# Router softmax in the attention phase: per-batch softmax regrouped into batches of four, with logits held in `sm_all`

A Trainium2 kernel in raw Bass, reviewed for correctness before it was run.

## The reference

~~~python
import numpy as np
import jax
import jax.numpy as jnp
def _softmax(x, axis=-1):
    return jax.nn.softmax(x, axis=axis)
def _gelu(x):
    return jax.nn.gelu(x, approximate=True)
def _silu(x):
    return jax.nn.silu(x)
def _sigmoid(x):
    return jax.nn.sigmoid(x)
def _layernorm(x, axis=-1, eps=1e-05):
    m = jnp.mean(x, axis=axis, keepdims=True)
    v = jnp.var(x, axis=axis, keepdims=True)
    return (x - m) / jnp.sqrt(v + eps)
def _scatter_add(tgt, idx, src, axis=0):
    return tgt.at[idx].add(src)
def _segment_sum(src, seg, n):
    return jax.ops.segment_sum(src, seg, n)
kernel_name = 'mk_flamingo_gated_d1_seqx_r2_5c27f4'
def setup_inputs(seed: int=0):
    np.random.seed(seed)
    _w = jnp.asarray
    def _rec_inputs():
        import jax
        import jax.numpy as jnp
        _rk = jax.random.key(seed)
        x = -0.0005207 + 1.001 * jax.random.normal(jax.random.fold_in(_rk, 1), (32, 512, 512), jnp.float32)
        _lenS = 512 - jax.random.randint(jax.random.fold_in(_rk, 7), (32,), 0, max(1, 512 // 4) + 1, jnp.int32)
        _lenS2 = 512 - jax.random.randint(jax.random.fold_in(_rk, 8), (32,), 0, max(1, 512 // 4) + 1, jnp.int32)
        _ctx_1024P = jax.random.normal(jax.random.fold_in(_rk, 11), (32, 16, 512), jnp.float32)
        _ctx_1024c = jax.random.dirichlet(jax.random.fold_in(_rk, 511), 0.3 * jnp.ones((16,), jnp.float32), (32, 512))
        _ctx_1024t = jnp.einsum('bsk,bkd->bsd', _ctx_1024c, _ctx_1024P)
        _ctx_1024t = _ctx_1024t * jax.lax.rsqrt(jnp.mean(jnp.square(_ctx_1024t)) + 1e-12) * 0.953939
        ctx_1024 = -0.000514642 + 1.00011 * (_ctx_1024t + 0.3 * jax.random.normal(jax.random.fold_in(_rk, 611), (32, 512, 512), jnp.float32))
        _g = jax.random.normal(jax.random.fold_in(_rk, 9001), (2, 1), jnp.float32)
        _g = jnp.sign(_g) * jnp.maximum(jnp.abs(_g), 1.0) + (_g == 0) * 1.0
        g_xattn = _g[0]
        g_ffn = _g[1]
        return (x, ctx_1024, g_xattn, g_ffn)
    x, ctx_1024, g_xattn, g_ffn = _rec_inputs()
    def _L0_xattn_setup():
        import jax, jax.numpy as jnp
        import numpy as np
        B, S, E, NH = (1, 1024, 512, 8)
        DH = E // NH
        EPS = 1e-06
        LN_EPS = 1e-05
        key = jax.random.key(seed)
        ks = jax.random.split(key, 8)
        q = jax.random.normal(ks[0], (B, S, E), dtype=jnp.float32)
        k = jax.random.normal(ks[1], (B, S, E), dtype=jnp.float32)
        v = jax.random.normal(ks[2], (B, S, E), dtype=jnp.float32)
        scale = 1.0 / np.sqrt(3 * E)
        igate_w = jax.random.normal(ks[3], (NH, 3 * E), dtype=jnp.float32) * scale
        igate_b = jax.random.normal(ks[4], (NH,), dtype=jnp.float32) * 0.1
        fgate_w = jax.random.normal(ks[5], (NH, 3 * E), dtype=jnp.float32) * scale
        fgate_b = jnp.linspace(3.0, 6.0, NH, dtype=jnp.float32)
        out_w = 1.0 + 0.1 * jax.random.normal(ks[6], (E,), dtype=jnp.float32)
        return {'q': q, 'k': k, 'v': v, 'igate_w': igate_w, 'igate_b': igate_b, 'fgate_w': fgate_w, 'fgate_b': fgate_b, 'out_w': out_w}
    _L0_xattn_all = _L0_xattn_setup()
    _L0_xattn_in = {k: v for k, v in _L0_xattn_all.items() if k in ('igate_w', 'igate_b', 'fgate_w', 'fgate_b', 'out_w')}
    del _L0_xattn_all
    def _L0_ffn_setup():
        import jax, jax.numpy as jnp
        import numpy as np
        B, S, H = (4, 1024, 512)
        E = 8
        GS = 2
        NG = E // GS
        F = int(H * 4 * (2.0 / 3.0))
        key = jax.random.key(seed)
        ks = jax.random.split(key, 7)
        sc_h = 1.0 / np.sqrt(H)
        sc_f = 1.0 / np.sqrt(F)
        return {'x': jax.random.normal(ks[0], (B, S, H), dtype=jnp.float32), 'Wr': jax.random.normal(ks[1], (H, E), dtype=jnp.float32) * sc_h, 'br': jnp.zeros((E,), dtype=jnp.float32), 'W_up': jax.random.normal(ks[2], (NG, H, F), dtype=jnp.float32) * sc_h, 'b_up': jax.random.normal(ks[3], (NG, F), dtype=jnp.float32) * 0.01, 'W_down': jax.random.normal(ks[4], (E, F, H), dtype=jnp.float32) * sc_f, 'b_down': jax.random.normal(ks[5], (E, H), dtype=jnp.float32) * 0.01}
    _L0_ffn_all = _L0_ffn_setup()
    _L0_ffn_in = {k: v for k, v in _L0_ffn_all.items() if k in ('Wr', 'br', 'W_up', 'b_up', 'W_down', 'b_down')}
    del _L0_ffn_all
    return {'x': x, 'ctx_1024': ctx_1024, 'g_xattn': g_xattn, 'g_ffn': g_ffn, 'L0_xattn_igate_w': _L0_xattn_in['igate_w'], 'L0_xattn_igate_b': _L0_xattn_in['igate_b'], 'L0_xattn_fgate_w': _L0_xattn_in['fgate_w'], 'L0_xattn_fgate_b': _L0_xattn_in['fgate_b'], 'L0_xattn_out_w': _L0_xattn_in['out_w'], 'L0_ffn_Wr': _L0_ffn_in['Wr'], 'L0_ffn_br': _L0_ffn_in['br'], 'L0_ffn_W_up': _L0_ffn_in['W_up'], 'L0_ffn_b_up': _L0_ffn_in['b_up'], 'L0_ffn_W_down': _L0_ffn_in['W_down'], 'L0_ffn_b_down': _L0_ffn_in['b_down']}
def reference(x, ctx_1024, g_xattn, g_ffn, L0_xattn_igate_w, L0_xattn_igate_b, L0_xattn_fgate_w, L0_xattn_fgate_b, L0_xattn_out_w, L0_ffn_Wr, L0_ffn_br, L0_ffn_W_up, L0_ffn_b_up, L0_ffn_W_down, L0_ffn_b_down):
    import jax
    import jax.numpy as jnp
    def _L0_xattn_ref(q, k, v, igate_w, igate_b, fgate_w, fgate_b, out_w):
        import jax, jax.numpy as jnp
        import numpy as np
        B, S, E, NH = (1, 1024, 512, 8)
        DH = E // NH
        EPS = 1e-06
        LN_EPS = 1e-05
        Bq, Sq, Eq = q.shape
        nh = igate_b.shape[0]
        dh = Eq // nh
        gi = jnp.concatenate([q, k, v], axis=-1)
        ig = (gi @ igate_w.T + igate_b).transpose(0, 2, 1)
        fg = (gi @ fgate_w.T + fgate_b).transpose(0, 2, 1)
        qh = q.reshape(Bq, Sq, nh, dh).transpose(0, 2, 1, 3)
        kh = k.reshape(Bq, Sq, nh, dh).transpose(0, 2, 1, 3)
        vh = v.reshape(Bq, Sq, nh, dh).transpose(0, 2, 1, 3)
        log_f = jax.nn.log_sigmoid(fg)
        cs = jnp.cumsum(log_f, axis=-1)
        diff = cs[..., :, None] - cs[..., None, :]
        mask = jnp.tril(jnp.ones((Sq, Sq), dtype=bool))
        log_fg_mat = jnp.where(mask, diff, -jnp.inf)
        log_D = log_fg_mat + ig[..., None, :]
        max_log_D = jnp.max(log_D, axis=-1, keepdims=True)
        D = jnp.exp(log_D - max_log_D)
        qk = jnp.einsum('bhsd,bhtd->bhst', qh, kh) / jnp.sqrt(jnp.float32(dh))
        C = qk * D
        normalizer = jnp.maximum(jnp.abs(C.sum(-1, keepdims=True)), jnp.exp(-max_log_D))
        h = jnp.einsum('bhst,bhtd->bhsd', C / (normalizer + EPS), vh)
        mean = h.mean(-1, keepdims=True)
        var = ((h - mean) ** 2).mean(-1, keepdims=True)
        hn = (h - mean) / jnp.sqrt(var + LN_EPS)
        hn = hn * out_w.reshape(nh, dh)[None, :, None, :]
        return hn.transpose(0, 2, 1, 3).reshape(Bq, Sq, Eq)
    def _L0_ffn_ref(x, Wr, br, W_up, b_up, W_down, b_down):
        import jax, jax.numpy as jnp
        import numpy as np
        B, S, H = (4, 1024, 512)
        E = 8
        GS = 2
        NG = E // GS
        F = int(H * 4 * (2.0 / 3.0))
        b, s, h = x.shape
        n_tok = b * s
        k = n_tok // E
        xf = x.reshape(n_tok, h)
        logits = xf @ Wr + br
        Sm = jax.nn.softmax(logits, axis=-1)
        G_t, idx_t = jax.lax.top_k(Sm.T, k)
        G = G_t.T
        idx = idx_t.T
        tokens = xf[idx]
        group = jnp.arange(E) // GS
        Wu = W_up[group]
        bu = b_up[group]
        mid = jax.nn.silu(jnp.einsum('keh,ehf->kef', tokens, Wu) + bu)
        out = jnp.einsum('kef,efh->keh', mid, W_down) + b_down
        y = jnp.zeros_like(xf).at[idx].add(G[..., None] * out)
        return y.reshape(b, s, h)
    x = x + jnp.tanh(g_xattn[0]) * _L0_xattn_ref(_layernorm(x, axis=-1), ctx_1024, ctx_1024, L0_xattn_igate_w, L0_xattn_igate_b, L0_xattn_fgate_w, L0_xattn_fgate_b, L0_xattn_out_w)
    x = x + jnp.tanh(g_ffn[0]) * _L0_ffn_ref(_layernorm(x, axis=-1), L0_ffn_Wr, L0_ffn_br, L0_ffn_W_up, L0_ffn_b_up, L0_ffn_W_down, L0_ffn_b_down)
    return x
_drawn_inputs = setup_inputs
def setup_inputs(seed=0):
    import zlib
    import numpy as np
    out = dict(_drawn_inputs(seed))
    spreads = {'L0_ffn_br': (0.0, 0.275)}
    factors = {'L0_xattn_igate_b': 64.0, 'L0_ffn_b_up': 35.449, 'L0_ffn_b_down': 21.532}
    for name, (base, spread) in spreads.items():
        noise = np.random.default_rng([zlib.crc32(name.encode()), seed]).standard_normal(out[name].shape)
        drawn = base * np.exp(spread * noise) if base else spread * noise
        out[name] = jnp.asarray(drawn.astype(out[name].dtype))
    for name, factor in factors.items():
        out[name] = (out[name] * factor).astype(out[name].dtype)
    return out
~~~

## The kernel before

This version passed the check below.

Parts that the change does not touch are left out, as marked.

~~~python
import numpy as np
import concourse.bass as bass
from concourse import mybir
from concourse.alu_op_type import AluOpType as ALU
from contextlib import ExitStack
FP32 = mybir.dt.float32
FP32R = mybir.dt.float32r
BF16 = mybir.dt.bfloat16
FP16 = mybir.dt.float16
U16 = mybir.dt.uint16
I32 = mybir.dt.int32
U32 = mybir.dt.uint32
ACT = mybir.ActivationFunctionType
AX = mybir.AxisListType
P = 128
E_DIM = 512
TILES = 4
SEQ = TILES * P
HEADS = 8
DH = E_DIM // HEADS
PAIRS = HEADS // 2
CH = E_DIM // P
VW = DH + 1
NEXP = 8
FDIM = int(E_DIM * 4 * (2.0 / 3.0))
FCH = -(-FDIM // P)
FLAST = FDIM - (FCH - 1) * P
SPARE = P - FLAST
LAID = 2 * FLAST - SPARE
XW = E_DIM + NEXP
QD = 32
LN_EPS = 1e-5
NORM_EPS = 1e-6
BIG = 1e30
XBUF = 5
VBUF = 2
CRING = 3
class Line:
    def __init__(self, sem):
        self.sem, self.n = sem, 0
    def inc(self, instruction, by=1):
        instruction.then_inc(self.sem, by)
        self.n += by
        return self.n
class Chain:
    def __init__(self, eng, sem):
        self.eng, self.line = eng, Line(sem)
    def __call__(self, instruction):
        self.eng.wait_ge(self.line.sem, self.line.inc(instruction))
def spread(ap, axis, n):
    ap = ap.unsqueeze(axis)
    return ap.to_broadcast([n if i == axis else s for i, s in enumerate(ap.shape)])
# ... lines 53 to 56 left out
def attention(nc, io, NB, dram, sm_all, tg, consts, stored, plan):
    x_v = io["x"].rearrange("b (j p) e -> b p j e", p=P)
    c_v = io["ctx"].rearrange("b (j p) e -> b p j e", p=P)
    k_v = io["ctxT"].rearrange("b (c p) s -> b p c s", p=P)
    out_v = io["out"].rearrange("b (j p) e -> b p j e", p=P)
    xf_v = dram["xf"].rearrange("(b j p) w -> b p j w", j=TILES, p=P)
    ident, identb, ones = consts["ident"], consts["identb"], consts["ones"]
    with ExitStack() as ctx:
        def sb(name, shape, dt=FP32):
            return ctx.enter_context(nc.sbuf_tensor(name, shape, dt))
        def pb(name, shape, dt=FP32):
            return ctx.enter_context(nc.psum_tensor(name, shape, dt))
        def sem(name):
            return ctx.enter_context(nc.semaphore(name))
# ... lines 71 to 78 left out
        C = sb("C", [P, CRING * 2, SEQ])
        qw = sb("qw", [P, 2, SEQ - P])
        uv = sb("uv", [P, TILES - 1, HEADS, VW])
        S = sb("S", [P, TILES - 1, PAIRS, VW])
# ... lines 83 to 96 left out
        Wr = sb("Wr", [P, CH, QD]); br = sb("br", [P, 1]); Wo = sb("Wo", [P, E_DIM])
        st = sb("st", [P, 2, TILES, 6]); mv = sb("mv", [P, 2, TILES, 2]); hs = sb("hs", [P, TILES * HEADS])
        vv = sb("vv", [P, (HEADS + 2) * TILES]); ll = sb("ll", [P, (HEADS + 2) * TILES]); rr = sb("rr", [P, (HEADS + 2) * TILES])
        tt = sb("tt", [P, (HEADS + 2) * TILES]); nn = sb("nn", [P, 2 * TILES])
        ssq = sb("ssq", [P, TILES * HEADS]); top = sb("top", [P, TILES * HEADS])
        N1, N2 = TILES * HEADS, TILES * HEADS + TILES
        lt = sb("lt", [P, TILES, NEXP]); mx = sb("mx", [P, TILES]); sx = sb("sx", [P, TILES]); ex = sb("ex", [P, TILES, NEXP])
        gwr = C[0:16, 0:3, :].rearrange("g n e -> g (n e)")
        heads = C[:, 4, 0:HEADS]
        T = [pb("T0", [P, SEQ]), pb("T1", [P, SEQ])]
        EX = pb("EX", [P, 2, SEQ])
        QK = pb("QK", [P, 2, SEQ])
        A = pb("A", [P, 2, TILES, P])
        names = ("tfull ta td clear ldw q lnv lnl gg rr xf1 xf2 gi gs ls cs xt xp nm nz xm into zx gx "
                 "ee dd qk cc af an sq sr x2 x2v lex smx hs vc uv "
                 "ldg rp x2t xf2v dchain achain pchain prep1 prep2 prep3").split()
        s = {n: sem("a_" + n) for n in names}
        s_xl = [[sem(f"a_xl{half}{i}") for i in range(XBUF)] for half in range(2)]
        s_xst, s_rows, s_probs = stored["x"], stored["rows"], stored["probs"]
        s_cd = [sem(f"a_cd{i}") for i in range(VBUF)]
        s_kt = [[sem(f"a_kt{half}{i}") for i in range(2)] for half in range(2)]
        def live(b):
            return 0 <= b < NB
        def iteration_fills(i):
            b1, b2, b5, b6 = i - 1, i - 2, i - 5, i - 6
            plan = [("qw", b2, 0, "dve", 0), ("q", b1, 0, "act", 1), ("q", b1, 1, "act", 2),
                    ("st", b2, 0, "act", 0), ("st", b2, 1, "dve", 3), ("st", b2, 2, "dve", 2), ("xfT", b5, 0, "act", 1),
                    ("qw", b2, 1, "dve", 0), ("scores", b2, 1, None, None), ("xfT", b5, 1, "act", 1),
                    ("xfT", b5, 2, "act", 0), ("q", b1, 2, "act", 2), ("q", b1, 3, "act", 1),
                    ("lt", b6, 0, "dve", 0), ("xfT", b5, 3, "act", 3),
                    ("qw", b2, 2, "dve", 1), ("scores", b2, 2, None, None), ("shift", b1, 0, "dve", 1), ("qw", b2, 3, "dve", 1),
                    ("gates", b1, 0, "dve", 0), ("lg", b5, 0, "act", 1), ("turn", b1, 0, "dve", 1)]
            if i >= NB + 2:
                free = [n for n in range(4) if n != {NB + 2: 0, NB + 3: 3, NB + 4: 2}[i]]
                plan = [("lt", b6, 0, "dve", 0)] if i == NB + 2 else []
                plan += [("xfT", b5, c, "act", free[c % 3]) for c in range(CH)]
                plan += [("lg", b5, 0, "act", free[1]), ("lt", b5, 0, "dve", {NB + 2: 3, NB + 3: 2, NB + 4: 3}[i])]
            return [f for f in plan if live(f[1])]
        banks = [T[0], T[1], QK[:, 0, :], QK[:, 1, :]]
        number, bank, freed, ahead, counts, latest, weighted, cleared = {}, {}, {}, {}, {"act": 0, "dve": 0}, {}, {}, {}
        for i in range(NB + 5):
            pair = 0
            for kind, b, k, who, side in iteration_fills(i):
# ... lines 140 to 151 left out
        def fill(pe, kind, b, k):
# ... lines 153 to 156 left out
            return bank[kind, b, k]
        def filled(eng, kind, b, k):
            wait_filled(eng, kind, b, k)
            return bank[kind, b, k]
# ... lines 161 to 164 left out
        def wait_x2(eng, b):
            eng.wait_ge(s["x2"], b + 1)
            if b == NB - 1:
                eng.wait_ge(s["x2v"], 1)
        def wait_rows(eng, b):
            eng.wait_ge(s["xf2"], b + 1)
            if b == NB - 1:
                eng.wait_ge(s["xf2v"], 1)
        def weigh_heads(step, eng, b, tiles):
            scale = rr[:, 0:N1].rearrange("p (j h) -> p j h", h=HEADS)
            for j in range(tiles.start, tiles.stop):
                n = nsb[:, b % 2, j, :, 0:DH]
                ins = eng.tensor_tensor(n, n, spread(scale[:, j, :], 2, DH), ALU.mult)
            step(ins)
        def weigh_columns(step, eng, b, tiles):
            for j in range(tiles.start, tiles.stop):
                n = nsb[:, b % 2, j, :, 0:DH]
# ... lines 182 to 186 left out
        with nc.Block() as block:
            @block.sync
            def _(sp):
# ... lines 190 to 192 left out
                def load_keys(b, half):
                    c = slice(half * CH // 2, (half + 1) * CH // 2)
                    if b >= 2:
                        sp.wait_ge(s["qk"], PAIRS * (b - 2) + (half + 1) * PAIRS // 2)
                    sp.dma_start(kT[:, b % 2, c, :], k_v[b][:, c, :]).then_inc(s_kt[half][b % 2], 16)
                def store_x2(b):
                    if 0 <= b < NB:
                        wait_x2(sp, b)
                        sp.dma_start(out_v[b], xs[:, b % XBUF, :, :]).then_inc(s_xst[b % XBUF], 16)
                def store_rows(b):
                    if 0 <= b < NB:
                        wait_rows(sp, b)
                        sp.dma_start(xf_v[b][:, :, 0:E_DIM], xfb[:, :, :]).then_inc(s_rows, 16)
                def store_probabilities(b):
                    if 0 <= b < NB:
                        sp.wait_ge(s["smx"], b + 1)
                        sp.dma_start(xf_v[b][:, :, E_DIM:XW], sm_all[:, b * TILES:(b + 1) * TILES, :]).then_inc(s_probs, 16)
                sp.dma_start(gwr[0:8, :], io["igw"]).then_inc(s["ldg"], 16)
                sp.dma_start(gwr[8:16, :], io["fgw"]).then_inc(s["ldg"], 16)
                load_x(0, 0)
                load_x(0, 1)
                sp.dma_start(kraw[:, 0, :, :], c_v[0]).then_inc(s_cd[0], 16)
                load_keys(0, 0)
                load_keys(0, 1)
                sp.wait_ge(s["clear"], 1)
                sp.dma_start(Wr[:, :, 0:NEXP], io["Wr"].rearrange("(c p) n -> p c n", p=P)).then_inc(s["ldw"], 16)
                sp.dma_start(Wo[:, :], io["outw"].partition_broadcast(P)).then_inc(s["ldw"], 16)
                for b in range(1, min(XBUF, NB)):
# ... lines 221 to 226 left out
                for i in range(NB + 2):
# ... lines 228 to 230 left out
                    if VBUF <= i < NB:
                        wait_filled(sp, "st", i - VBUF, TILES - 2)
                        sp.wait_ge(s["vc"], i - VBUF + 1)
                        sp.dma_start(kraw[:, i % VBUF, :, :], c_v[i]).then_inc(s_cd[i % VBUF], 16)
                    if 2 <= i < NB:
                        load_keys(i, 0)
                    store_rows(i - 5)
                    store_x2(i - 4)
                    store_probabilities(i - 7)
                    if XBUF <= i + 1 < NB:
                        sp.wait_ge(s_xst[(i + 1) % XBUF], 16 * ((i + 1) // XBUF))
                        sp.wait_ge(s["xf1"], i + 1 - XBUF + 1)
                        load_x(i + 1, 0)
                    if 2 <= i < NB:
                        load_keys(i, 1)
                store_rows(NB - 3)
                store_x2(NB - 2)
                store_probabilities(NB - 5)
                store_rows(NB - 2)
                store_x2(NB - 1)
                store_probabilities(NB - 4)
                store_rows(NB - 1)
                store_probabilities(NB - 3)
                store_probabilities(NB - 2)
                store_probabilities(NB - 1)
            @block.gpsimd
            def _(pool):
                step = Chain(pool, s["pchain"])
                for n in range(2):
                    step(pool.memset(vc[:, n, :, :, DH:VW], 1.0))
                def constants():
# ... lines 262 to 309 left out
                def centred_values(b):
                    pool.wait_ge(s_cd[b % VBUF], 16 * (b // VBUF + 1))
                    src = kraw[:, b % VBUF, :, :].rearrange("p j (h d) -> p j h d", d=DH)
                    if b >= 2:
                        pool.wait_ge(s["af"], PAIRS * (b - 1))
                    pool.wait_ge(s["hs"], b + 1)
                    step(pool.tensor_scalar(hs[:, :], hs[:, :], 1.0 / DH, None, ALU.mult))
                    for j in range(TILES):
                        ins = pool.tensor_tensor(vc[:, b % 2, j, :, 0:DH], src[:, j, :, :], spread(hs[:, j * HEADS:(j + 1) * HEADS], 2, DH), ALU.subtract)
                    ins.then_inc(s["vc"], 1)
                    pool.wait_ge(s["vc"], b + 1)
                def weigh_v(b):
                    wait_taken(pool, "turn", b, 0)
                    if b >= 1:
                        wait_filled(pool, "st", b - 1, TILES - 2)
                    for j in range(TILES - 1):
                        pool.tensor_tensor(uv[:, j, :, :], vc[:, b % 2, j, :, :], spread(tm[:, b % 2, 0, j, :], 2, VW), ALU.mult)\
                            .then_inc(s["uv"], 1)
                    pool.wait_ge(s["uv"], (TILES - 1) * (b + 1))
                def split_climb(b):
                    wait_taken(pool, "shift", b, 0)
                    if b >= 2:
                        pool.wait_ge(s["ee"], 2 * PAIRS * (b - 1))
                    step(pool.tensor_scalar(climb_low[:, :], rise[:, :], lows[:, 0:1], None, ALU.mult))
                    pool.tensor_tensor(climb[:, b % 2, :], rise[:, :], climb_low[:, :].bitcast(FP32), ALU.subtract).then_inc(s["rp"], 1)
                    pool.wait_ge(s["rp"], b + 1)
                for i in range(NB + 2):
# ... lines 337 to 346 left out
                    if live(b3):
                        weigh_columns(step, pool, b3, slice(0, TILES))
                        for j in range(TILES):
# ... lines 350 to 352 left out
                            if b3 == NB - 2 and j < TILES - 1:
                                ins.then_inc(s["x2t"], 1)
                        ins.then_inc(s["x2"], 1)
                        pool.wait_ge(s["x2"], b3 + 1)
                    elif live(b1):
                        weigh_v(b1)
                pool.wait_ge(s["rr"], NB + 3)
                weigh_heads(step, pool, NB - 1, slice(0, 1))
                add_rows(pool, NB - 1, 0).then_inc(s["x2"], 1)
                pool.wait_ge(s["x2"], NB)
                plan.fill(pool, low[:, :])
            @block.scalar
            def _(act):
                step = Chain(act, s["achain"])
                def rsqrt_guess(i):
                    act.wait_ge(s["lnv"], i + 1)
                    act.activation(ll[:, :], vv[:, :], ACT.Ln).then_inc(s["lnl"], 1)
                    act.wait_ge(s["lnl"], i + 1)
                    act.activation(rr[:, :], ll[:, :], ACT.Exp, scale=-0.5).then_inc(s["gg"], 1)
                def exponentials(b):
                    wait_taken(act, "lt", b, 0)
                    act.activation(ex[:, :, :], lt[:, :, :], ACT.Exp).then_inc(s["lex"], 1)
                def turned(b, c):
                    t = filled(act, "q", b, c)
                    act.activation(qT[:, b % 2, c, :], t[:, :], ACT.Copy).then_inc(s["ta"], 1)
                def turned_rows(b, c):
                    t = filled(act, "xfT", b, c)
                    if c == 0 and b >= 1:
                        wait_filled(act, "lg", b - 1, 0)
                    act.activation(xfT[:, c, :], t[:, :], ACT.Copy).then_inc(s["ta"], 1)
                def decay_factors(b, p):
                    g = PAIRS * b + p
                    if g >= CRING:
                        act.wait_ge(s["af"], g - CRING + 1)
                    act.wait_ge(s["ee"], 2 * g + 2)
                    first = 2 * (g % CRING)
                    act.activation(C[:, first:first + 2, :].rearrange("t r (a n) -> t r a n", a=2),
                                   EX[:, :, :].rearrange("t a (r n) -> t r a n", r=2), ACT.Exp).then_inc(s["dd"], 1)
                def first_state(b):
                    t = filled(act, "st", b, 0)
                    act.activation(S[:, 0, :, :].rearrange("k c w -> k (c w)"), t[:, 0:PAIRS * VW], ACT.Copy).then_inc(s["ta"], 1)
                def numerators(b, p):
                    g = PAIRS * b + p
                    act.wait_ge(s["af"], g + 1)
                    if p == 0 and b >= 2:
                        act.wait_ge(s["x2"], b - 1)
                    act.activation(nsb[:, b % 2, :, 2 * p:2 * p + 2, :].rearrange("p j a w -> p a j w"), A[:, :, :, 0:VW], ACT.Copy)\
                       .then_inc(s["an"], 1)
                def squares(b, p):
                    g = PAIRS * b + p
                    act.wait_ge(s["an"], g + 1)
                    if g >= 2:
                        act.wait_ge(s["sr"], g - 1)
                    act.activation(sq[:, g % 2, :, :].rearrange("p j (a d) -> p j a d", d=DH), nsb[:, b % 2, :, 2 * p:2 * p + 2, 0:DH],
                                   ACT.Square).then_inc(s["sq"], 1)
                def first_norm(b, rows):
                    if rows[0] == 0:
# ... lines 410 to 428 left out
                def logit_rows(b):
                    t = filled(act, "lg", b, 0)
                    if b >= 1:
                        wait_filled(act, "lt", b - 1, 0)
                    act.activation(lg[:, :], t[:, 0:P], ACT.Identity, bias=br[:, :]).then_inc(s["ta"], 1)
                def log_sigmoid(b):
# ... lines 435 to 448 left out
                def gate_factors(b):
                    act.wait_ge(s["nm"], b + 1)
                    if b >= 1:
                        wait_filled(act, "turn", b - 1, 0)
                    act.activation(wt[:, :], rise[:, :], ACT.Exp, bias=fall[:, P - 1:P]).then_inc(s["zx"], 1)
                    act.wait_ge(s["nz"], b + 1)
                    act.activation(nr[:, :], nr[:, :], ACT.Exp, scale=-1.0).then_inc(s["zx"], 1)
                    act.wait_ge(s["xm"], b + 1)
                    act.activation(bank["gates", b, 0][:, 0:P], fall[:, :], ACT.Exp, bias=prior[:, 1, TILES - 1:TILES]).then_inc(s["into"], 1)
                act.preload_act_table_set("natural_log_exp_and_others")
                act.wait_ge(s["clear"], 1)
# ... lines 460 to 462 left out
                for j in range(TILES):
                    act.dma_start(br[QD * j:QD * j + NEXP, :], io["br"].unsqueeze(1)).then_inc(s["ldw"], 16)
                for i in range(NB + 2):
                    b1, b2, b3, b4, b5, b6 = i - 1, i - 2, i - 3, i - 4, i - 5, i - 6
                    if live(b3):
                        numerators(b3, 3)
                    if live(b1):
                        if b1 >= 2:
                            act.wait_ge(s["qk"], PAIRS * (b1 - 1))
                            wait_taken(act, "qw", b1 - 2, PAIRS - 1)
                        for c in range(2):
# ... lines 474 to 486 left out
                        numerators(b2, 0)
                    if live(b5):
                        turned_rows(b5, 2)
                    if live(b1):
                        turned(b1, 2)
                        turned(b1, 3)
                    if live(b5):
                        turned_rows(b5, 3)
                    if live(b2):
                        squares(b2, 0)
                        decay_factors(b2, 2)
                    if live(b6):
                        exponentials(b6)
                    rsqrt_guess(i)
                    if live(b1):
                        log_sigmoid(b1)
                    if live(b4):
                        second_norm(b4, (0,))
                    if live(b2):
# ... lines 506 to 508 left out
                    if live(b2):
                        decay_factors(b2, 3)
                    if live(b4):
                        second_norm(b4, (1,))
                    if live(b2):
                        squares(b2, 1)
                    if live(b5):
                        logit_rows(b5)
                    if live(i):
                        first_norm(i, (0,))
                    if live(b1):
                        gate_factors(b1)
                    if live(b2):
# ... lines 522 to 529 left out
                        squares(b2, 2)
                b, a = NB - 1, NB - 2
                second_norm(a - 1, (2, 3))
                numerators(b, 3)
                squares(b, 3)
                rsqrt_guess(NB + 2)
                exponentials(a - 2)
                for c in range(CH):
                    turned_rows(a - 1, c)
                logit_rows(a - 1)
                second_norm(a, (0, 1, 2, 3))
                for c in range(CH):
                    turned_rows(a, c)
                rsqrt_guess(NB + 3)
                second_norm(b, (0,))
                exponentials(a - 1)
                logit_rows(a)
                exponentials(a)
                for c in range(CH):
                    turned_rows(b, c)
                logit_rows(b)
                exponentials(b)
            @block.tensor
            def _(pe):
                pe.wait_ge(s["ldg"], 2 * 16)
                pe.wait_ge(consts["sem"], consts["ready"])
                for c in range(3 * CH):
                    mm = pe.transpose(EX[:, 1, 16 * c:16 * c + 16], gwr[:, c * P:(c + 1) * P], ident[0:16, 0:16])
# ... lines 558 to 571 left out
                def logits(b):
                    t = fill(pe, "lg", b, 0)
                    wait_taken(pe, "xfT", b, CH - 1)
                    for c in range(CH):
                        for j in range(TILES):
# ... lines 577 to 579 left out
                def turn_logits(b):
                    t = fill(pe, "lt", b, 0)
                    wait_taken(pe, "lg", b, 0)
                    pe.transpose(t[:, 0:P], lg[:, :], ident[:, :]).then_inc(s["tfull"], 1)
                def gates(b):
                    t = fill(pe, "gates", b, 0)
# ... lines 586 to 746 left out
            def _(dve):
# ... lines 748 to 773 left out
                    return ins
                def head_sums(b):
                    dve.wait_ge(s_cd[b % VBUF], 16 * (b // VBUF + 1))
                    if b >= 1:
                        dve.wait_ge(s["vc"], b)
                    dve.tensor_reduce(hs[:, :], kraw[:, b % VBUF, :, :].rearrange("p j (h d) -> p (j h) d", d=DH), AX.X, ALU.add).then_inc(s["hs"], 1)
                def shifted_logits(b):
                    t = filled(dve, "lt", b, 0)
                    l3 = t[:, 0:P].rearrange("p (j n) -> p j n", n=QD)[:, :, 0:NEXP]
                    step(dve.tensor_reduce(mx[:, :], l3, AX.X, ALU.max))
                    dve.tensor_tensor(lt[:, :, :], l3, spread(mx[:, :], 2, NEXP), ALU.subtract).then_inc(s["td"], 1)
                def probabilities(b):
                    dve.wait_ge(s["lex"], b + 1)
                    step(dve.tensor_reduce(sx[:, :], ex[:, :, :], AX.X, ALU.add))
                    step(dve.reciprocal(sx[:, :], sx[:, :]))
                    dve.tensor_tensor(sm_all[:, b * TILES:(b + 1) * TILES, :], ex[:, :, :], spread(sx[:, :], 2, NEXP), ALU.mult).then_inc(s["smx"], 1)
                def square_sums(b, p):
                    g = PAIRS * b + p
                    dve.wait_ge(s["sq"], g + 1)
                    dve.tensor_reduce(ssq[:, :].rearrange("p (j h) -> p j h", h=HEADS)[:, :, 2 * p:2 * p + 2],
                                      sq[:, g % 2, :, :].rearrange("p j (a d) -> p j a d", d=DH), AX.X, ALU.add).then_inc(s["sr"], 1)
                def head_variances(b):
                    n = nsb[:, b % 2, :, :, :].rearrange("p j h w -> p (j h) w")[:, :, DH:DH + 1]
                    low_bound = tm[:, b % 2, 1, :, :].rearrange("p j h -> p (j h)").unsqueeze(2)
                    t = top[:, :].unsqueeze(2)
                    dve.wait_ge(s["sq"], PAIRS * (b + 1))
                    step(dve.tensor_tensor(t, n, low_bound, ALU.max))
                    step(dve.scalar_tensor_tensor(out=t, in0=n, scalar=-1.0, in1=t, op0=ALU.mult, op1=ALU.max))
                    step(dve.tensor_scalar(top[:, :], top[:, :], NORM_EPS, 1e18, ALU.add, ALU.min))
                    step(dve.scalar_tensor_tensor(out=top[:, :], in0=top[:, :], scalar=LN_EPS, in1=top[:, :], op0=ALU.mult, op1=ALU.mult))
                    dve.wait_ge(s["sr"], PAIRS * (b + 1))
                    step(dve.scalar_tensor_tensor(out=vv[:, 0:N1], in0=ssq[:, :], scalar=1.0 / DH, in1=top[:, :], op0=ALU.mult, op1=ALU.add))
                def row_variances(i):
# ... lines 807 to 825 left out
                def last_rows(b):
                    dve.wait_ge(s["rr"], b + 4)
                    weigh_heads(step, dve, b, slice(1, TILES))
                    for j in range(1, TILES):
                        ins = add_rows(dve, b, j)
                    ins.then_inc(s["x2v"], 1)
                    dve.wait_ge(s["x2v"], 1)
                def last_norm(b):
                    dve.wait_ge(s["rr"], b + 5)
                    wait_filled(dve, "xfT", b - 1, CH - 1)
                    dve.wait_ge(s_rows, 16 * b)
                    for j in range(1, TILES):
# ... lines 838 to 872 left out
                def gate_runs(b):
# ... lines 874 to 881 left out
                    if b >= 1:
                        dve.wait_ge(s["rp"], b)
                    dve.tensor_tensor(rise[:, :], g[:, 0:P], cs[:, :], ALU.add).then_inc(s["td"], 1)
                    wait_taken(dve, "shift", b, 0)
                    step(dve.tensor_tensor_scan(run, rise[:, :], f, -3.0e38, ALU.max, ALU.bypass))
                    dve.tensor_tensor(ends[:, 0, :], t[:, 3 * P - 1:3 * P].to_broadcast([P, TILES]), own[:, :], ALU.mult).then_inc(s["xp"], 1)
                def gate_peaks(b):
# ... lines 889 to 892 left out
                    incoming = prior[:, 1, TILES - 1:TILES]
                    dve.tensor_scalar(fall[:, :], run, incoming, -1.0, ALU.max, ALU.mult).then_inc(s["nm"], 1)
                    if b >= 1:
                        wait_filled(dve, "turn", b - 1, 0)
                    dve.scalar_tensor_tensor(out=nr[:, :], in0=run, scalar=incoming, in1=cs[:, :], op0=ALU.max, op1=ALU.subtract).then_inc(s["nz"], 1)
                    step(dve.tensor_scalar(held[:, 0, :], run, incoming, lows[:, 0:1], ALU.max, ALU.mult))
                    for j in range(TILES):
# ... lines 900 to 903 left out
                def inner_factors(b):
# ... lines 905 to 910 left out
                    dve.tensor_tensor(steps[:, :, :].rearrange("p j h -> p (j h)"), spot[:, :, :].rearrange("p j h -> p (j h)"),
                                      t[:, P - 1:P].to_broadcast([P, 2 * HEADS]), ALU.mult).then_inc(s["td"], 1)
                for i in range(NB + 2):
                    b1, b2, b3, b4, b6 = i - 1, i - 2, i - 3, i - 4, i - 6
# ... lines 915 to 930 left out
                        weighted_scores(b2, 1)
                    if live(b4):
                        wait_x2(dve, b4)
                        step(row_moments(xs[:, b4 % XBUF, :, :], 1))
                    if live(b3):
                        head_variances(b3)
                    if live(b6):
                        shifted_logits(b6)
                    if live(i):
                        step(row_moments(xs[:, i % XBUF, :, :], 0, [(lane[i % XBUF], 16 * (i // XBUF + 1)) for lane in s_xl]))
                    row_variances(i)
                    if live(b2):
                        weighted_queries(b2, 2)
                    reciprocal_roots(i)
# ... lines 945 to 952 left out
                    if live(b2):
                        weighted_scores(b2, 3)
                    if live(b1):
                        inner_factors(b1)
                    if live(b2):
                        square_sums(b2, 0)
                    if live(b6):
                        probabilities(b6)
                    if live(b1):
                        turned_gates(b1)
                b, a = NB - 1, NB - 2
                square_sums(b, 1)
                weigh_early(b, 0)
                weigh_early(b, 1)
                square_sums(b, 2)
                weigh_early(b, 2)
                for j in range(TILES - 1):
                    dve.wait_ge(s["x2t"], j + 1)
                    row_stats(a, j)
                dve.wait_ge(s["x2"], a + 1)
                row_stats(a, TILES - 1)
                square_sums(b, 3)
                head_variances(b)
                row_totals()
                row_variances(NB + 2)
                shifted_logits(a - 2)
                weigh_early(b, 3)
                reciprocal_roots(NB + 2)
                last_rows(b)
                for j in range(1, TILES):
                    row_stats(b, j)
                dve.wait_ge(s["x2"], b + 1)
                row_stats(b, 0)
                row_totals()
                row_variances(NB + 3)
                probabilities(a - 2)
                shifted_logits(a - 1)
                reciprocal_roots(NB + 3)
                last_norm(b)
                probabilities(a - 1)
                shifted_logits(a)
                probabilities(a)
                shifted_logits(b)
                probabilities(b)
def weight_pieces():
    pieces = []
    for e in range(NEXP):
        if e % 2 == 0:
            pieces += [("up", e, c, c + 1) for c in range(CH)]
        pieces += [("down", e, c, min(c + 2, FCH)) for c in range(0, FCH, 2)]
    return pieces
class Weights:
    def __init__(self, nc, io, ctx):
        def sb(name, shape, dt):
            return ctx.enter_context(nc.sbuf_tensor(name, shape, dt))
# ... lines 1008 to 1012 left out
        self.loaded = [ctx.enter_context(nc.semaphore(f"w_loaded{n}")) for n in range(2)]
        self.hi_done = ctx.enter_context(nc.semaphore("w_hi_done"))
        self.lo_done = ctx.enter_context(nc.semaphore("w_lo_done"))
        self.laid = ctx.enter_context(nc.semaphore("w_laid"))
# ... lines 1017 to 1058 left out
class Steps:
    TOP_BIT = 29
    LOWER = 16
    def __init__(self, nc, ctx, K):
        def sb(name, shape, dt=FP32):
            return ctx.enter_context(nc.sbuf_tensor("c_" + name, shape, dt))
# ... lines 1065 to 1069 left out
        R = len(self.rounds)
# ... lines 1071 to 1074 left out
        self.made = ctx.enter_context(nc.semaphore("c_made"))
# ... lines 1076 to 1087 left out
    MADE = 7
class Select:
    def __init__(self, nc, ctx, plan, sm_all, slots, ident, banks):
        def sb(name, shape, dt=FP32):
            return ctx.enter_context(nc.sbuf_tensor("c_" + name, shape, dt))
# ... lines 1093 to 1109 left out
        self.bank = ctx.enter_context(nc.psum_tensor("c_bank", [P, 512], FP32))
        self.score, self.key = self.bank[:, 0:P], self.bank[:, P:2 * P]
        self.first = banks + [self.bank]
        self.laid, self.asked, self.answered, self.own, self.ids, self.lain, self.placed = (
            ctx.enter_context(nc.semaphore("c_" + n)) for n in ("laid", "asked", "answered", "own", "ids", "lain", "placed"))
# ... lines 1115 to 1125 left out
    LAID = 3
# ... lines 1127 to 1249 left out
def experts(nc, io, dram, sm_all, slots, weights, tg, consts, stored, plan, NTOK, K):
    BLK = 4 * P
    BPE = K // BLK
    NBLK = NEXP * BPE
# ... lines 1254 to 1256 left out
    with ExitStack() as ctx:
        def sb(name, shape, dt=FP32):
            return ctx.enter_context(nc.sbuf_tensor(name, shape, dt))
        def sem(name):
            return ctx.enter_context(nc.semaphore("e_" + name))
# ... lines 1262 to 1270 left out
        UP = [ctx.enter_context(nc.psum_tensor(f"UP{n}", [P, BLK], FP32)) for n in range(3)]
        DN = [ctx.enter_context(nc.psum_tensor(f"DN{n}", [P, E_DIM], FP32)) for n in range(2)]
        T = [ctx.enter_context(nc.psum_tensor(f"TT{n}", [P, BLK], FP32)) for n in range(2)]
# ... lines 1274 to 1291 left out
        SELECT_AT = (-1, 5)
# ... lines 1293 to 1301 left out
        with nc.Block() as block:
# ... lines 1303 to 1322 left out
            def _(pool):
# ... lines 1324 to 1330 left out
                            ap=slots[:, 4 * n + t:4 * n + t + 1], axis=0)).then_inc(s_rows[t], 16)
                select.constants(pool)
                pool.tensor_copy(identr[:, :], ident[:, :]).then_inc(s["unit"], 1)
                for m in range(first):
                    weights.lo(pool, m)
                pool.wait_ge(stored["rows"], 16 * (NTOK // SEQ))
                pool.wait_ge(stored["probs"], 16 * (NTOK // SEQ))
                gather(0)
                for k in range(XBUF):
                    pool.wait_ge(stored["x"][k], 16 * len(range(k, NTOK // SEQ, XBUF)))
                for n in range(NBLK):
                    if n + 1 < NBLK:
                        gather(n + 1)
                    for t in range(4):
# ... lines 1345 to 1349 left out
                        pool.indirect_dma_start(out_rows, bass.IndirectOffsetOnAxis(ap=slots[:, m:m + 1], axis=0),
                                                y[:, t, :], None, compute_op=ALU.add).then_inc(s_sc[t], 16)
                for t in range(4):
                    pool.wait_ge(s_sc[t], 16 * NBLK)
            @block.scalar
            def _(act):
                def turn_hi(n, c):
                    act.wait_ge(s["tfull"], CH * n + c + 1)
                    act.activation(xT[0][:, c, :], turned(n, c)[:, :], ACT.Copy).then_inc(s["thi"], 1)
                for m in range(first):
                    weights.hi(act, m)
                act.preload_act_table_set("silu_and_others")
                act.wait_ge(s["bup"], 16 * NEXP)
                for c in range(CH):
                    turn_hi(0, c)
# ... lines 1365 to 1509 left out
def program(nc, x, ctx_, ctx_T, g_x, g_f, igw, igb, fgw, fgb, outw, Wr, br, Wup, bup, Wdown, bdown, out):
    NB = x.shape[0]
    NTOK = NB * SEQ
    K = NTOK // NEXP
    io = dict(x=x, ctx=ctx_, ctxT=ctx_T, igw=igw, igb=igb, fgw=fgw, fgb=fgb, outw=outw, Wr=Wr, br=br,
              Wup=Wup, bup=bup, Wdown=Wdown, bdown=bdown, out=out)
    dram = {
        "xf": nc.dram_tensor("rows_scratch", (NTOK, XW), FP32).ap(),
    }
    with ExitStack() as c:
        def sb(name, shape, dt=FP32):
            return c.enter_context(nc.sbuf_tensor(name, shape, dt))
# ... lines 1522 to 1525 left out
        s_con, s_g, s_tg = (c.enter_context(nc.semaphore(n)) for n in ("s_con", "s_g", "s_tg"))
# ... lines 1527 to 1541 left out
        stored = dict(x=[c.enter_context(nc.semaphore(f"a_xst{i}")) for i in range(XBUF)],
                      rows=c.enter_context(nc.semaphore("a_rows")), probs=c.enter_context(nc.semaphore("a_probs")))
# ... lines 1544 to 1550 left out
_INS = ["x", "ctx_1024", "g_xattn", "g_ffn", "L0_xattn_igate_w", "L0_xattn_igate_b", "L0_xattn_fgate_w", "L0_xattn_fgate_b",
        "L0_xattn_out_w", "L0_ffn_Wr", "L0_ffn_br", "L0_ffn_W_up", "L0_ffn_b_up", "L0_ffn_W_down", "L0_ffn_b_down"]
def kernel(**inputs):
# ... lines 1554 to 1557 left out
    for name in _INS:
        a = np.ascontiguousarray(inputs[name])
        arrays[f"in_{name}"] = a
        args.append(nc.dram_tensor(f"in_{name}", a.shape, mybir.dt.from_np(a.dtype), kind="ExternalInput").ap())
        if name == "ctx_1024":
            by_feature = np.ascontiguousarray(a.transpose(0, 2, 1))
            arrays["in_ctx_by_feature"] = by_feature
            args.append(nc.dram_tensor("in_ctx_by_feature", by_feature.shape, mybir.dt.from_np(by_feature.dtype), kind="ExternalInput").ap())
    shape = inputs["x"].shape
    args.append(nc.dram_tensor("out_x", shape, FP32, kind="ExternalOutput").ap())
# ... lines 1568 to 1571 left out
~~~

## The change

The router softmax ran once per batch, with small Vector and Scalar instructions and one small DMA each time. Now ScalarE copies each batch's turned logits from PSUM straight into `sm_all`, and the max, subtract, exponential, sum and scale run in place over four batches at once. The probabilities are stored by one DMA per group. This cuts the count of fixed-cost instructions and frees the `lt` bank without waiting for VectorE.

~~~diff
--- before.py
+++ after.py
@@ -34,8 +34,9 @@
 BIG = 1e30
 XBUF = 5
 VBUF = 2
 CRING = 3
+GROUP = 4
 class Line:
     def __init__(self, sem):
         self.sem, self.n = sem, 0
     def inc(self, instruction, by=1):
@@ -59,8 +60,9 @@
     c_v = io["ctx"].rearrange("b (j p) e -> b p j e", p=P)
     k_v = io["ctxT"].rearrange("b (c p) s -> b p c s", p=P)
     out_v = io["out"].rearrange("b (j p) e -> b p j e", p=P)
     xf_v = dram["xf"].rearrange("(b j p) w -> b p j w", j=TILES, p=P)
+    probs_v = dram["xf"].rearrange("(t p) w -> p t w", p=P)
     ident, identb, ones = consts["ident"], consts["identb"], consts["ones"]
     with ExitStack() as ctx:
         def sb(name, shape, dt=FP32):
             return ctx.enter_context(nc.sbuf_tensor(name, shape, dt))
@@ -99,17 +101,17 @@
         vv = sb("vv", [P, (HEADS + 2) * TILES]); ll = sb("ll", [P, (HEADS + 2) * TILES]); rr = sb("rr", [P, (HEADS + 2) * TILES])
         tt = sb("tt", [P, (HEADS + 2) * TILES]); nn = sb("nn", [P, 2 * TILES])
         ssq = sb("ssq", [P, TILES * HEADS]); top = sb("top", [P, TILES * HEADS])
         N1, N2 = TILES * HEADS, TILES * HEADS + TILES
-        lt = sb("lt", [P, TILES, NEXP]); mx = sb("mx", [P, TILES]); sx = sb("sx", [P, TILES]); ex = sb("ex", [P, TILES, NEXP])
+        mx = sb("mx", [P, GROUP * TILES]); sx = sb("sx", [P, GROUP * TILES])
         gwr = C[0:16, 0:3, :].rearrange("g n e -> g (n e)")
         heads = C[:, 4, 0:HEADS]
         T = [pb("T0", [P, SEQ]), pb("T1", [P, SEQ])]
         EX = pb("EX", [P, 2, SEQ])
         QK = pb("QK", [P, 2, SEQ])
         A = pb("A", [P, 2, TILES, P])
         names = ("tfull ta td clear ldw q lnv lnl gg rr xf1 xf2 gi gs ls cs xt xp nm nz xm into zx gx "
-                 "ee dd qk cc af an sq sr x2 x2v lex smx hs vc uv "
+                 "ee dd qk cc af an sq sr x2 x2v lex lm smx hs vc uv "
                  "ldg rp x2t xf2v dchain achain pchain prep1 prep2 prep3").split()
         s = {n: sem("a_" + n) for n in names}
         s_xl = [[sem(f"a_xl{half}{i}") for i in range(XBUF)] for half in range(2)]
         s_xst, s_rows, s_probs = stored["x"], stored["rows"], stored["probs"]
@@ -122,16 +124,16 @@
             plan = [("qw", b2, 0, "dve", 0), ("q", b1, 0, "act", 1), ("q", b1, 1, "act", 2),
                     ("st", b2, 0, "act", 0), ("st", b2, 1, "dve", 3), ("st", b2, 2, "dve", 2), ("xfT", b5, 0, "act", 1),
                     ("qw", b2, 1, "dve", 0), ("scores", b2, 1, None, None), ("xfT", b5, 1, "act", 1),
                     ("xfT", b5, 2, "act", 0), ("q", b1, 2, "act", 2), ("q", b1, 3, "act", 1),
-                    ("lt", b6, 0, "dve", 0), ("xfT", b5, 3, "act", 3),
+                    ("lt", b6, 0, "act", 0), ("xfT", b5, 3, "act", 3),
                     ("qw", b2, 2, "dve", 1), ("scores", b2, 2, None, None), ("shift", b1, 0, "dve", 1), ("qw", b2, 3, "dve", 1),
                     ("gates", b1, 0, "dve", 0), ("lg", b5, 0, "act", 1), ("turn", b1, 0, "dve", 1)]
             if i >= NB + 2:
                 free = [n for n in range(4) if n != {NB + 2: 0, NB + 3: 3, NB + 4: 2}[i]]
-                plan = [("lt", b6, 0, "dve", 0)] if i == NB + 2 else []
+                plan = [("lt", b6, 0, "act", 0)] if i == NB + 2 else []
                 plan += [("xfT", b5, c, "act", free[c % 3]) for c in range(CH)]
-                plan += [("lg", b5, 0, "act", free[1]), ("lt", b5, 0, "dve", {NB + 2: 3, NB + 3: 2, NB + 4: 3}[i])]
+                plan += [("lg", b5, 0, "act", free[1]), ("lt", b5, 0, "act", {NB + 2: 3, NB + 3: 2, NB + 4: 3}[i])]
             return [f for f in plan if live(f[1])]
         banks = [T[0], T[1], QK[:, 0, :], QK[:, 1, :]]
         number, bank, freed, ahead, counts, latest, weighted, cleared = {}, {}, {}, {}, {"act": 0, "dve": 0}, {}, {}, {}
         for i in range(NB + 5):
@@ -202,12 +204,12 @@
                 def store_rows(b):
                     if 0 <= b < NB:
                         wait_rows(sp, b)
                         sp.dma_start(xf_v[b][:, :, 0:E_DIM], xfb[:, :, :]).then_inc(s_rows, 16)
-                def store_probabilities(b):
-                    if 0 <= b < NB:
-                        sp.wait_ge(s["smx"], b + 1)
-                        sp.dma_start(xf_v[b][:, :, E_DIM:XW], sm_all[:, b * TILES:(b + 1) * TILES, :]).then_inc(s_probs, 16)
+                def store_probabilities(n):
+                    sp.wait_ge(s["smx"], n + 1)
+                    tiles = slice(n * GROUP * TILES, (n + 1) * GROUP * TILES)
+                    sp.dma_start(probs_v[:, tiles, E_DIM:XW], sm_all[:, tiles, :]).then_inc(s_probs, 16)
                 sp.dma_start(gwr[0:8, :], io["igw"]).then_inc(s["ldg"], 16)
                 sp.dma_start(gwr[8:16, :], io["fgw"]).then_inc(s["ldg"], 16)
                 load_x(0, 0)
                 load_x(0, 1)
@@ -235,25 +237,23 @@
                     if 2 <= i < NB:
                         load_keys(i, 0)
                     store_rows(i - 5)
                     store_x2(i - 4)
-                    store_probabilities(i - 7)
+                    if i >= GROUP + 7 and (i - 7) % GROUP == 0:
+                        store_probabilities((i - 7) // GROUP - 1)
                     if XBUF <= i + 1 < NB:
                         sp.wait_ge(s_xst[(i + 1) % XBUF], 16 * ((i + 1) // XBUF))
                         sp.wait_ge(s["xf1"], i + 1 - XBUF + 1)
                         load_x(i + 1, 0)
                     if 2 <= i < NB:
                         load_keys(i, 1)
                 store_rows(NB - 3)
                 store_x2(NB - 2)
-                store_probabilities(NB - 5)
                 store_rows(NB - 2)
                 store_x2(NB - 1)
-                store_probabilities(NB - 4)
                 store_rows(NB - 1)
-                store_probabilities(NB - 3)
-                store_probabilities(NB - 2)
-                store_probabilities(NB - 1)
+                for n in range((NB - 6) // GROUP, NB // GROUP):
+                    store_probabilities(n)
             @block.gpsimd
             def _(pool):
                 step = Chain(pool, s["pchain"])
                 for n in range(2):
@@ -368,11 +368,16 @@
                     act.wait_ge(s["lnv"], i + 1)
                     act.activation(ll[:, :], vv[:, :], ACT.Ln).then_inc(s["lnl"], 1)
                     act.wait_ge(s["lnl"], i + 1)
                     act.activation(rr[:, :], ll[:, :], ACT.Exp, scale=-0.5).then_inc(s["gg"], 1)
-                def exponentials(b):
-                    wait_taken(act, "lt", b, 0)
-                    act.activation(ex[:, :, :], lt[:, :, :], ACT.Exp).then_inc(s["lex"], 1)
+                def shelve_logits(b):
+                    t = filled(act, "lt", b, 0)
+                    act.activation(sm_all[:, b * TILES:(b + 1) * TILES, :], t[:, 0:P].rearrange("p (j n) -> p j n", n=QD)[:, :, 0:NEXP],
+                                   ACT.Copy).then_inc(s["ta"], 1)
+                def exponentials(n):
+                    group = sm_all[:, n * GROUP * TILES:(n + 1) * GROUP * TILES, :]
+                    act.wait_ge(s["lm"], n + 1)
+                    act.activation(group, group, ACT.Exp).then_inc(s["lex"], 1)
                 def turned(b, c):
                     t = filled(act, "q", b, c)
                     act.activation(qT[:, b % 2, c, :], t[:, :], ACT.Copy).then_inc(s["ta"], 1)
                 def turned_rows(b, c):
@@ -489,15 +494,15 @@
                         turned_rows(b5, 2)
                     if live(b1):
                         turned(b1, 2)
                         turned(b1, 3)
+                    if live(b6):
+                        shelve_logits(b6)
                     if live(b5):
                         turned_rows(b5, 3)
                     if live(b2):
                         squares(b2, 0)
                         decay_factors(b2, 2)
-                    if live(b6):
-                        exponentials(b6)
                     rsqrt_guess(i)
                     if live(b1):
                         log_sigmoid(b1)
                     if live(b4):
@@ -511,8 +516,10 @@
                     if live(b4):
                         second_norm(b4, (1,))
                     if live(b2):
                         squares(b2, 1)
+                    if live(b6) and (b6 + 1) % GROUP == 0:
+                        exponentials(b6 // GROUP)
                     if live(b5):
                         logit_rows(b5)
                     if live(i):
                         first_norm(i, (0,))
@@ -532,24 +539,25 @@
                 second_norm(a - 1, (2, 3))
                 numerators(b, 3)
                 squares(b, 3)
                 rsqrt_guess(NB + 2)
-                exponentials(a - 2)
+                shelve_logits(a - 2)
                 for c in range(CH):
                     turned_rows(a - 1, c)
                 logit_rows(a - 1)
                 second_norm(a, (0, 1, 2, 3))
+                shelve_logits(a - 1)
                 for c in range(CH):
                     turned_rows(a, c)
                 rsqrt_guess(NB + 3)
                 second_norm(b, (0,))
-                exponentials(a - 1)
                 logit_rows(a)
-                exponentials(a)
+                shelve_logits(a)
                 for c in range(CH):
                     turned_rows(b, c)
                 logit_rows(b)
-                exponentials(b)
+                shelve_logits(b)
+                exponentials(b // GROUP)
             @block.tensor
             def _(pe):
                 pe.wait_ge(s["ldg"], 2 * 16)
                 pe.wait_ge(consts["sem"], consts["ready"])
@@ -776,18 +784,19 @@
                     dve.wait_ge(s_cd[b % VBUF], 16 * (b // VBUF + 1))
                     if b >= 1:
                         dve.wait_ge(s["vc"], b)
                     dve.tensor_reduce(hs[:, :], kraw[:, b % VBUF, :, :].rearrange("p j (h d) -> p (j h) d", d=DH), AX.X, ALU.add).then_inc(s["hs"], 1)
-                def shifted_logits(b):
-                    t = filled(dve, "lt", b, 0)
-                    l3 = t[:, 0:P].rearrange("p (j n) -> p j n", n=QD)[:, :, 0:NEXP]
-                    step(dve.tensor_reduce(mx[:, :], l3, AX.X, ALU.max))
-                    dve.tensor_tensor(lt[:, :, :], l3, spread(mx[:, :], 2, NEXP), ALU.subtract).then_inc(s["td"], 1)
-                def probabilities(b):
-                    dve.wait_ge(s["lex"], b + 1)
-                    step(dve.tensor_reduce(sx[:, :], ex[:, :, :], AX.X, ALU.add))
+                def shifted_logits(n):
+                    wait_taken(dve, "lt", (n + 1) * GROUP - 1, 0)
+                    group = sm_all[:, n * GROUP * TILES:(n + 1) * GROUP * TILES, :]
+                    step(dve.tensor_reduce(mx[:, :], group, AX.X, ALU.max))
+                    dve.tensor_tensor(group, group, spread(mx[:, :], 2, NEXP), ALU.subtract).then_inc(s["lm"], 1)
+                def probabilities(n):
+                    group = sm_all[:, n * GROUP * TILES:(n + 1) * GROUP * TILES, :]
+                    dve.wait_ge(s["lex"], n + 1)
+                    step(dve.tensor_reduce(sx[:, :], group, AX.X, ALU.add))
                     step(dve.reciprocal(sx[:, :], sx[:, :]))
-                    dve.tensor_tensor(sm_all[:, b * TILES:(b + 1) * TILES, :], ex[:, :, :], spread(sx[:, :], 2, NEXP), ALU.mult).then_inc(s["smx"], 1)
+                    dve.tensor_tensor(group, group, spread(sx[:, :], 2, NEXP), ALU.mult).then_inc(s["smx"], 1)
                 def square_sums(b, p):
                     g = PAIRS * b + p
                     dve.wait_ge(s["sq"], g + 1)
                     dve.tensor_reduce(ssq[:, :].rearrange("p (j h) -> p j h", h=HEADS)[:, :, 2 * p:2 * p + 2],
@@ -933,10 +942,10 @@
                         wait_x2(dve, b4)
                         step(row_moments(xs[:, b4 % XBUF, :, :], 1))
                     if live(b3):
                         head_variances(b3)
-                    if live(b6):
-                        shifted_logits(b6)
+                    if live(b6) and (b6 + 1) % GROUP == 0:
+                        shifted_logits(b6 // GROUP)
                     if live(i):
                         step(row_moments(xs[:, i % XBUF, :, :], 0, [(lane[i % XBUF], 16 * (i // XBUF + 1)) for lane in s_xl]))
                     row_variances(i)
                     if live(b2):
@@ -955,10 +964,10 @@
                     if live(b1):
                         inner_factors(b1)
                     if live(b2):
                         square_sums(b2, 0)
-                    if live(b6):
-                        probabilities(b6)
+                    if live(b6 - 1) and b6 % GROUP == 0:
+                        probabilities(b6 // GROUP - 1)
                     if live(b1):
                         turned_gates(b1)
                 b, a = NB - 1, NB - 2
                 square_sums(b, 1)
@@ -974,9 +983,8 @@
                 square_sums(b, 3)
                 head_variances(b)
                 row_totals()
                 row_variances(NB + 2)
-                shifted_logits(a - 2)
                 weigh_early(b, 3)
                 reciprocal_roots(NB + 2)
                 last_rows(b)
                 for j in range(1, TILES):
@@ -984,17 +992,13 @@
                 dve.wait_ge(s["x2"], b + 1)
                 row_stats(b, 0)
                 row_totals()
                 row_variances(NB + 3)
-                probabilities(a - 2)
-                shifted_logits(a - 1)
+                probabilities((a - 2) // GROUP - 1)
                 reciprocal_roots(NB + 3)
                 last_norm(b)
-                probabilities(a - 1)
-                shifted_logits(a)
-                probabilities(a)
-                shifted_logits(b)
-                probabilities(b)
+                shifted_logits(b // GROUP)
+                probabilities(b // GROUP)
 def weight_pieces():
     pieces = []
     for e in range(NEXP):
         if e % 2 == 0:
@@ -1333,9 +1337,9 @@
                 pool.tensor_copy(identr[:, :], ident[:, :]).then_inc(s["unit"], 1)
                 for m in range(first):
                     weights.lo(pool, m)
                 pool.wait_ge(stored["rows"], 16 * (NTOK // SEQ))
-                pool.wait_ge(stored["probs"], 16 * (NTOK // SEQ))
+                pool.wait_ge(stored["probs"], 16 * (NTOK // SEQ // GROUP))
                 gather(0)
                 for k in range(XBUF):
                     pool.wait_ge(stored["x"][k], 16 * len(range(k, NTOK // SEQ, XBUF)))
                 for n in range(NBLK):
~~~

## The check

The check is the build for the chip, then a run in the instruction-level simulator with its race detector on. The run must end, and the outputs must be finite and agree with the reference within bounds. The ways it can end:

A. it passes
B. a data race: two accesses to the same memory (SBUF, PSUM or DRAM) that nothing orders, a PSUM bank conflict among them
C. a semaphore race: a wait that different increments can meet, or an increment or clear that is not ordered with a wait and can change what the wait sees
D. deadlock or hang: instructions wait on each other for ever, whether the build finds the cycle, the simulator stops, or the run times out
E. NaN or inf turns up in an output or on the way
F. wrong values: finite, but they differ from the reference by more than the check allows
G. a read of memory that was never written or still holds another tile's data, or an access out of bounds
H. the build refuses the kernel: no space, an operand or instruction that the hardware rules do not allow, or a check of the builder such as low-precision accumulation
I. the chip stops the program with an error

## The review, before the run

Numbers used: `NB` = 32 (x has 32 batches), `TILES` = 4, `GROUP` = 4, so there are 8 groups.

**Take order on `ta` and `td`.** `lt` moves from "dve" to "act" in the fill plan, so ScalarE must take banks in plan order.
- In the loop the plan reads xfT 2, q 2, q 3, lt, xfT 3, lg. ScalarE runs `turned_rows(b5, 2)`, `turned(b1, 2)`, `turned(b1, 3)`, `shelve_logits(b6)`, `turned_rows(b5, 3)`, `logit_rows(b5)`. They match.
- In the tail the plan reads lt 28, xfT 29, lg 29, lt 29, xfT 30, lg 30, lt 30, xfT 31, lg 31, lt 31. ScalarE's tail has the same order.
- `td` loses exactly the increment that `shifted_logits` used to make.

**Trip counts.**
- Shelving: loop b6 = 0..27, tail 28..31, so 32.
- `shifted_logits` and `exponentials`: loop b6 = 3, 7, …, 27 gives n = 0..6. The tail's `b // GROUP` gives 7.
- `probabilities`: loop b6 = 4, 8, …, 24 gives n = 0..5. The tail gives `(a - 2) // GROUP - 1` = 6, then 7.
- Stores: i = 11, 15, …, 31 gives n = 0..5, then `range((NB - 6) // GROUP, NB // GROUP)` gives 6 and 7. That is 8 × 16, equal to `16 * (NTOK // SEQ // GROUP)`.

**Deadlock in the loop.** `shifted_logits` now waits for ScalarE's shelving in the same trip.
- `lt` reuses bank 0 after xfT 2. The old wait for the `lt` fill therefore already required `turned_rows(b5, 2)`, and ScalarE's `numerators(b2, 0)` before it.
- Between that point and shelving come only two q copies, whose fills precede `lt` on TensorE.
- `rsqrt_guess(i)`, which needs later VectorE work, follows shelving. No cycle.
- `exponentials` comes after `rsqrt_guess(i)`, whose `lnv` wait already lies past `lm`.

**Deadlock in the tail.** `probabilities(6)` needs `lex` ≥ 7, given in trip 33. `last_norm` needs `s_rows` ≥ 496, and all row stores are issued before SP waits for groups 6 and 7. `shifted_logits(7)` follows `last_norm`, so TensorE can finish batch 31.

**`sm_all`.** One chain orders it: shelve → `ta` → max and subtract → `lm` → exp → `lex` → sum and scale → `smx` → DMA. The wait on batch 4n+3's count covers the three earlier copies, since one engine makes every `ta` increment. Groups are disjoint columns. The in-place operands coincide exactly, and the step chain completes each reduce before its result is used.

**`mx`, `sx`.** `probabilities(n)` waits on `lex`, which follows the last read of `mx`, before `shifted_logits(n+1)`. `sx` is next written four trips later, behind many chained steps; the old code reused it more tightly.

**Lost transitive ordering.**
- VectorE no longer waits for the `lt` fill each trip, but `weighted_queries(b2, 2)` waits for a later fill after only statistics work.
- TensorE loses the `td` wait before gates, but scores 2, earlier in the plan, depends on VectorE's `weighted_scores(b2, 1)`, which follows VectorE's last take of bank 0 before gates.
- `reciprocal_roots(i)` already covers the old per-trip `lex` point through `gg`.
- SP waits on `smx` less often, but loads keep their own waits on `s_xst`, `xf1`, `vc` and `qk`.

**PSUM.** Gates and the tail's fills wait for the recorded taker of the bank, now ScalarE. The tail bank choices (lt 28 on 0, lt 29 on 3, lt 30 on 2, lt 31 on 3) are unchanged and each reuse follows a take.

**Layout and DRAM.** `"(t p) w -> p t w"` with t = 4b + j agrees with `"(b j p) w"` and with `sm_all`. Probability columns 512..519 are disjoint from the row columns; the old tail also left those two stores unordered for batch 31.

**Numerics.** Copying fp32 logits is exact, and max subtraction remains before exp. `Copy` was already in use under this table set.

**Least trust:** the ScalarE tail, where four shelvings interleave with fills whose TensorE code is not shown. The plan order fixes the `tfull` numbering, and ScalarE agrees with it.

Chances: A 91%, B 3%, C 1%, D 2%, E 0.5%, F 1%, G 0.5%, H 0.7%, I 0.3%.

Forecast: A.

## The result

The version passed the check. It also gave the right result on a Trainium2 chip.

## Why

`NB` is 32 and `GROUP` is 4, so there are 8 groups. The check passed and a chip gave the right result. The slips named below were not run.

**One chain per group.** ScalarE copies logits into `sm_all` and raises `ta`. VectorE begins with `wait_taken(dve, "lt", (n + 1) * GROUP - 1, 0)`, on the group's last batch. All four copies come from ScalarE in code order, so that one wait covers the earlier three. Then `lm`, `lex` and `smx` pass the group to the exponential, back to VectorE, and to the store. A wait on batch `n * GROUP` would not itself have covered the three later copies.

**Place of `shelve_logits` on ScalarE.** The plan lists xfT 2, q 2, q 3, lt, xfT 3, and ScalarE takes the banks in that order. The plan's mark was changed from "dve" to "act" to match the engine that now raises `ta`. Had the mark stayed "dve", the recorded taker would have been the wrong engine.

**No cycle in the loop.** On VectorE, `shifted_logits(b6 // GROUP)` stands before `row_variances(i)`. On ScalarE, `shelve_logits(b6)` stands before `rsqrt_guess(i)`, which waits for `lnv`. So the shelving is not held by that `lnv` wait. Had it stood after `rsqrt_guess(i)`, VectorE would have waited for the shelving while ScalarE waited for `lnv`. This takes `row_variances(i)` to lead to `lnv`; its body is not printed.

**No cycle in the tail.**
- On VectorE, `last_norm(b)` stands before `shifted_logits(b // GROUP)`. The latter needs the turned logits of batch 31, and so batch 31's normalised rows.
- On SP, `store_rows(NB - 2)` stands before the last loop of `store_probabilities`. `last_norm` waits for `s_rows` at 16 × 31.
- A store of group 7 placed ahead of that row store would have waited for `smx`, which comes after `last_norm`, while `last_norm` waited for the row store.

**Counts.**
- `shelve_logits` runs for b6 = 0 to 27 in the loop and for 28 to 31 in the tail.
- `shifted_logits` and `exponentials` run for n = 0 to 6 in the loop and 7 in the tail.
- `probabilities` runs for n = 0 to 5 in the loop, then 6 and 7.
- Stores run at i = 11, 15, …, 31 for n = 0 to 5, then 6 and 7. The total is 8 × 16 = 128, equal to `16 * (NTOK // SEQ // GROUP)`. The old wait of 512 would never have been met.

**Scratch and layout.** `probabilities(n)` waits for `lex`, which follows `lm` and so the last read of `mx`. For `sx`, the stepped reduce of the next `shifted_logits` lies between two uses, as in the old tail, which passed. Row t·128 + p with t = 4b + j is the same row in both DRAM views.

**Numerics.** The maximum is still subtracted before the exponential, and the logits are copied fp32 to fp32.

**Not settled.** The bodies of `wait_taken`, `wait_filled` and most of TensorE are not printed, so bank numbering rests partly on the pass. The 8 groups depend on 4 dividing 32; another batch count was not run. No timing is shown.

## On a chip

A simulator pass leaves open what depends on the silicon, such as a Scalar function missing from the loaded table set, which by the Trainium skill (the ScalarE activation LUT page) gives a wrong result without a fault. Here the chip run gave the right result, so nothing of that kind spoiled that run; it does not show that every timing of the engines is safe.

## The review in hindsight

The forecast was right. The step that decided it was the deadlock check: "`shifted_logits` now waits for ScalarE's shelving in the same trip". The review then placed the shelving ahead of `rsqrt_guess(i)` and found nothing before it that needs later VectorE work. The group and store counts, worked out to 8 × 16, closed another place where a regrouping could hang.

One step was loose. The review says "`sx` is next written four trips later", which holds for n = 0 to 4. After group 5 the next write is in the tail, with three whole trips between. Groups 6 and 7 both have their `probabilities` in the tail, with no four trips between them. What lies between them is `reciprocal_roots(NB + 3)`, `last_norm` and the stepped reduce of `shifted_logits(b // GROUP)`. The comparison with the old code's tighter reuse carries that case, so the conclusion stands.

## What to carry to other kernels

When per-trip work is regrouped, list the group numbers that the loop and the tail each produce, on every engine, and match their count, times the increment, against the final wait. When a buffer's taker moves to another engine, check that its place in that engine's code agrees with the fill plan, and that nothing ahead of it waits for work that comes after the new wait. In a drain tail, place each new wait against the stores and norms that must run before it.
